# A change to a kernel

A Trainium2 kernel in Tile for eight cores. Each change is traced through the code before it is run; then its result is given, and at the end why.

## The inputs

From the reference program:

~~~python
kernel_name = 'mk_xattn_ffn_d1_seqx_r8_81a49a'
~~~

The reference program's inputs, by name, type and shape, before any split over the cores:

~~~text
x: bfloat16 [16, 128, 128]
ctx_1024: bfloat16 [16, 120, 128]
L0_xattn_Wq: bfloat16 [128, 128]
L0_xattn_bq: bfloat16 [128]
L0_xattn_Wk: bfloat16 [128, 128]
L0_xattn_bk: bfloat16 [128]
L0_xattn_Wv: bfloat16 [128, 128]
L0_xattn_bv: bfloat16 [128]
L0_ffn_Wqkv: bfloat16 [6, 128, 3072]
L0_ffn_q_scale: bfloat16 [6, 64]
L0_ffn_k_scale: bfloat16 [6, 64]
L0_ffn_Wo: bfloat16 [6, 1024, 128]
L0_ffn_ln_g: bfloat16 [6, 128]
L0_ffn_ln_b: bfloat16 [6, 128]
L0_ffn_W1: bfloat16 [6, 128, 682]
L0_ffn_b1: bfloat16 [6, 682]
L0_ffn_W2: bfloat16 [6, 341, 128]
L0_ffn_b2: bfloat16 [6, 128]
~~~

## The kernel

This version passes the check below.

~~~python
import numpy as np
import ml_dtypes
from concourse import mybir
F32 = mybir.dt.float32
BF = mybir.dt.bfloat16
AF = mybir.ActivationFunctionType
OP = mybir.AluOpType
DEPTH = 6
HEADS = 16
NB = 2
T = 128
D = 128
CTX = 120
DI = 341
NEG = -1.0e15
LN2 = 0.6931471805599453
def input_shard_spec():
    s = ("core_a", "core_b", "hbm")
    return {"x": (s, None, None), "ctx_1024": (s, None, None)}
def _rope_tables():
    half = np.arange(0, 64, 2, dtype=np.float32)
    inv_freq = (1.0 / 10000.0 ** (half / 64)).astype(np.float32)
    t = np.arange(T, dtype=np.float32)
    freqs = t[:, None] * inv_freq[None, :]
    freqs = np.concatenate([freqs, freqs], -1)
    base = (half + 0.4 * 64) / (1.4 * 64)
    power = (t - T // 2) / 16
    scale = base[None, :] ** power[:, None]
    scale = np.concatenate([scale, scale], -1)
    sgn = np.where(np.arange(64) < 32, -1.0, 1.0)[None, :]
    cos, sin = np.cos(freqs), np.sin(freqs)
    tabs = [8.0 * cos * scale, 8.0 * sin * scale * sgn, cos / scale, sin / scale * sgn]
    out = np.zeros((128, 4, T), np.float32)
    for i, a in enumerate(tabs):
        out[0:64, i] = a.T
        out[64:128, i] = a.T
    return out
def _consts_bf16():
    c = {}
    m = np.full((128, 128), -1.0 / 128, np.float32)
    m[np.arange(128), np.arange(128)] = 127.0 / 128
    c["center"] = m
    c["ones"] = np.full((128, 128), 1.0 / 128, np.float32)
    c["ident"] = np.eye(128, dtype=np.float32)
    z = np.zeros((128, 62), np.float32)
    z[0:64, 30] = 1.0
    z[64:128, 31] = 1.0
    c["hot"] = np.concatenate([z, np.zeros((128, 2), np.float32)], 1)
    ma = np.zeros((4, 32, 4, 2, 64), np.float32)
    mb = np.zeros((4, 32, 2, 4, 32), np.float32)
    for w in range(4):
        for h in range(HEADS):
            pair, par = h // 2, h % 2
            ma[w, h, w, pair // 4] = 1.0
            mb[w, h, par, pair % 4] = 1.0
    c["ma"] = ma.reshape(128, 512)
    c["mb"] = mb.reshape(128, 256)
    st = np.zeros((2, 64, 64), np.float32)
    k = np.arange(64)
    for i in range(32):
        st[:, i, :] = np.where((k >= i) & (k <= i + 32), 0.0, NEG)[None]
    st[:, 32, :] = np.where(k < 32, NEG, 0.0)[None]
    c["mst"] = st.reshape(128, 64)
    mv = np.zeros((2, 64, 4, 4, 32), np.float32)
    for i in range(32):
        mv[:, i, :, :, i] = 1.0
    mv[:, 32, 0, :, :] = 1.0
    c["mmv"] = mv.reshape(128, 512)
    names = list(c)
    offs, o = {}, 0
    for n in names:
        offs[n] = (o, c[n].shape[1])
        o += c[n].shape[1]
    return np.concatenate([c[n] for n in names], 1).astype(ml_dtypes.bfloat16), offs
def kernel(tc, ins, outs):
    nc = tc.nc
    out = outs[0]
    V, S, G, PE = nc.vector, nc.scalar, nc.gpsimd, nc.tensor
    cb_np, offs = _consts_bf16()
    cb_dram = nc.inline_tensor(cb_np, name="cb_const")
    rope_dram = nc.inline_tensor(_rope_tables().reshape(128, 512), name="rope_const")
    from contextlib import ExitStack
    with ExitStack() as es:
        cp = es.enter_context(tc.sbuf_pool(name="cp", bufs=1))
        wk = es.enter_context(tc.sbuf_pool(name="wk", bufs=2))
        pj = es.enter_context(tc.psum_pool(name="pj", bufs=3))
        ps = es.enter_context(tc.psum_pool(name="ps", bufs=1))
        xin = cp.tile([128, NB, D], BF, name="xin")
        nc.sync.dma_start(out=xin[:], in_=ins["x"][:, :, :].rearrange("b t d -> t b d"))
        cin = cp.tile([CTX, NB, D], BF, name="cin")
        nc.scalar.dma_start(out=cin[:], in_=ins["ctx_1024"][:, :, :].rearrange("b t d -> t b d"))
        cb = cp.tile([128, cb_np.shape[1]], BF, name="cb")
        nc.sync.dma_start(out=cb[:], in_=cb_dram[:, :])
        def C(n):
            o, l = offs[n]
            return cb[:, o : o + l]
        ident = C("ident")
        xw = cp.tile([128, 3, D], BF, name="xw")
        for i, n in enumerate(("Wq", "Wk", "Wv")):
            nc.scalar.dma_start(out=xw[:, i, :], in_=ins["L0_xattn_" + n][:, :])
        sv = cp.tile([64, 128], BF, name="sv")
        V.memset(sv[:], 0.0)
        for i, n in enumerate(("bq", "bk", "bv")):
            nc.sync.dma_start(out=sv[i : i + 1, :], in_=ins["L0_xattn_" + n].rearrange("(o d) -> o d", o=1))
        nc.sync.dma_start(out=sv[4:10, :], in_=ins["L0_ffn_ln_g"][:, :])
        nc.sync.dma_start(out=sv[10:16, :], in_=ins["L0_ffn_ln_b"][:, :])
        nc.sync.dma_start(out=sv[16:22, :], in_=ins["L0_ffn_b2"][:, :])
        for i, n in enumerate(("q_scale", "k_scale")):
            src = ins["L0_ffn_" + n]
            r = 24 + 12 * i
            dv = sv[r : r + 6, :].rearrange("p (a d) -> p a d", a=2)
            for a in range(2):
                nc.scalar.dma_start(out=dv[:, a, :], in_=src[:, :])
            dv = sv[r + 6 : r + 12, :].rearrange("p (a t d) -> p a t d", a=2, t=2)
            for a in range(2):
                nc.scalar.dma_start(out=dv[:, a, 0, :], in_=src[:, 32:64])
                nc.scalar.dma_start(out=dv[:, a, 1, :], in_=src[:, 0:32])
        rope = cp.tile([128, 4, T], F32, name="rope")
        nc.sync.dma_start(out=rope[:], in_=rope_dram[:, :].rearrange("p (a t) -> p a t", a=4))
        wqkv, wrot, wo, w1, w2, b1 = [], [], [], [], [], []
        for l in range(DEPTH):
            a = cp.tile([128, 3072], BF, name=f"wqkv{l}")
            nc.sync.dma_start(out=a[:], in_=ins["L0_ffn_Wqkv"][l, :, :])
            wqkv.append(a)
            a = cp.tile([128, 8, D], BF, name=f"wo{l}")
            nc.sync.dma_start(out=a[:], in_=ins["L0_ffn_Wo"][l, :, :].rearrange("(r p) n -> p r n", p=128))
            wo.append(a)
            a = cp.tile([128, 2, 384], BF, name=f"w1{l}")
            G.memset(a[:], 0.0)
            nc.sync.dma_start(out=a[:, :, 0:DI], in_=ins["L0_ffn_W1"][l, :, :].rearrange("p (g n) -> p g n", g=2))
            w1.append(a)
            a = cp.tile([128, 3, D], BF, name=f"w2{l}")
            G.memset(a[:], 0.0)
            nc.sync.dma_start(out=a[:, 0:2, :], in_=ins["L0_ffn_W2"][l, 0:256, :].rearrange("(r p) n -> p r n", p=128))
            nc.sync.dma_start(out=a[0 : DI - 256, 2, :], in_=ins["L0_ffn_W2"][l, 256:DI, :])
            w2.append(a)
            a = cp.tile([1, 2, 384], BF, name=f"b1{l}")
            G.memset(a[:], 0.0)
            nc.sync.dma_start(out=a[:, :, 0:DI], in_=ins["L0_ffn_b1"][l : l + 1, :].rearrange("p (g n) -> p g n", g=2))
            b1.append(a)
            a = cp.tile([128, 32, 2, 32], BF, name=f"wrot{l}")
            src = wqkv[l][:, 0:2048].rearrange("p (h t d) -> p h t d", t=2, d=32)
            for t in range(2):
                G.tensor_copy(a[:, :, t, :], src[:, :, 1 - t, :])
            wrot.append(a)
        onesr = cp.tile([1, T], BF, name="onesr")
        V.memset(onesr[:], 1.0)
        eps = cp.tile([128, 1], F32, name="eps")
        V.memset(eps[:], 1e-5)
        rb = cp.tile([128, 1], F32, name="rb")
        V.memset(rb[:], 10.0 * LN2)
        rlall = cp.tile([128, DEPTH, NB, 2, 2, 4], F32, name="rlall")
        kp, sqk, vsb, xs = [], [], [], []
        for b in range(NB):
            a = cp.tile([128, 8, 32 + T], BF, name=f"kp{b}")
            V.memset(a[:, :, 0:32], 0.0)
            kp.append(a)
            a = cp.tile([128, 8, 32 + T], BF, name=f"sqk{b}")
            V.memset(a[:, :, 0:32], 1.0)
            sqk.append(a)
            a = cp.tile([128, 4, 8, 65], BF, name=f"vsb{b}")
            G.memset(a[:], 0.0)
            G.memset(a[:, :, :, 64:65], 1.0)
            vsb.append(a)
            r = []
            for i in range(2):
                a = cp.tile([128, T], BF, name=f"xs{b}{i}")
                V.memset(a[:, 0:1], 0.0)
                r.append(a)
            xs.append(r)
        svp = ps.tile([128, 64], BF, name="svp", tag="sm", bufs=1)
        PE.transpose(svp[:], sv[:], ident[0:64, 0:64])
        svt = cp.tile([128, 64], F32, name="svt")
        V.tensor_copy(svt[:], svp[:])
        tabs = []
        for l in range(DEPTH):
            a = cp.tile([128, 4, T], BF, name=f"tab{l}")
            for i, r in enumerate((24, 30, 36, 42)):
                V.tensor_scalar(a[:, i, :], rope[:, i, :], svt[:, r + l : r + l + 1], None, op0=OP.mult)
            tabs.append(a)
        def ln(src_bf, dst, pre):
            xc = ps.tile([128, 2, T], F32, name=pre + "xc", tag="sm", bufs=1)
            PE.matmul(xc[:, 0, :], C("center"), src_bf, start=True, stop=True)
            sq = wk.tile([128, T], BF, name=pre + "sq", tag="lnsq")
            S.activation(sq[:], xc[:, 0, :], AF.Square)
            PE.matmul(xc[:, 1, :], C("ones"), sq[:], start=True, stop=True)
            lv = wk.tile([128, T], F32, name=pre + "lv", tag="lnlv")
            S.activation(lv[:], xc[:, 1, :], AF.Ln, bias=eps[:, 0:1])
            rs = wk.tile([128, T], F32, name=pre + "rs", tag="lnrs")
            S.activation(rs[:], lv[:], AF.Exp, scale=-0.5)
            V.tensor_tensor(dst, xc[:, 0, :], rs[:], op=OP.mult)
        def set_xs(b, i, y, x, bias):
            t = xs[b][i]
            if bias is None:
                V.tensor_tensor(t[0:64, :], y[0:64, :], x[0:64, :], op=OP.add)
                V.tensor_tensor(t[64:128, 1:T], y[64:128, 0 : T - 1], x[64:128, 0 : T - 1], op=OP.add)
            else:
                V.scalar_tensor_tensor(t[0:64, :], y[0:64, :], bias[0:64], x[0:64, :], op0=OP.add, op1=OP.add)
                V.scalar_tensor_tensor(
                    t[64:128, 1:T], y[64:128, 0 : T - 1], bias[64:128], x[64:128, 0 : T - 1], op0=OP.add, op1=OP.add
                )
            return t
        xcur = [None, None]
        xa = [None, None]
        def xattn(b):
            p = f"xa{b}"
            tp = pj.tile([128, 2, T], BF, name=p + "tp", tag="pj")
            PE.transpose(tp[:, 0, :], xin[:, b, :], ident)
            PE.transpose(tp[:, 1, 0:CTX], cin[:, b, :], ident[0:CTX, 0:CTX])
            xt = wk.tile([128, 2, T], BF, name=p + "xt", tag="xt")
            V.tensor_copy(xt[:, 0, :], tp[:, 0, :])
            V.tensor_copy(xt[:, 1, 0:CTX], tp[:, 1, 0:CTX])
            xn = wk.tile([128, T], BF, name=p + "xn", tag="xn")
            ln(xt[:, 0, :], xn[:], p)
            pr = pj.tile([128, 4, T], F32, name=p + "pr", tag="pj")
            PE.matmul(pr[:, 0, 0:CTX], xw[:, 1, :], xt[:, 1, 0:CTX], start=True, stop=True)
            PE.matmul(pr[0:CTX, 1, :], xt[:, 1, 0:CTX], xw[:, 2, :], start=True, stop=True)
            PE.matmul(pr[:, 2, :], xw[:, 0, :], xn[:], start=True, stop=True)
            qkT = wk.tile([128, 3, T], BF, name=p + "qkT", tag="qkT")
            V.tensor_scalar(qkT[:, 1, 0:CTX], pr[:, 0, 0:CTX], svt[:, 1:2], None, op0=OP.add)
            V.tensor_copy(qkT[0:CTX, 2, :], pr[0:CTX, 1, :])
            V.tensor_scalar(qkT[:, 0, :], pr[:, 2, :], svt[:, 0:1], None, op0=OP.add)
            sc = pj.tile([128, T], F32, name=p + "sc", tag="pj")
            PE.matmul(sc[:, 0:CTX], qkT[:, 0, :], qkT[:, 1, 0:CTX], start=True, stop=True)
            mx = wk.tile([128, 2], F32, name=p + "mx", tag="mx")
            V.tensor_reduce(mx[:, 0:1], sc[:, 0:CTX], axis=mybir.AxisListType.X, op=OP.max)
            isq = float(1.0 / np.sqrt(128.0))
            V.tensor_scalar(mx[:, 0:1], mx[:, 0:1], -isq, None, op0=OP.mult)
            ex = wk.tile([128, T], F32, name=p + "ex", tag="ex")
            S.activation(ex[:, 0:CTX], sc[:, 0:CTX], AF.Exp, bias=mx[:, 0:1], scale=isq, accum_out=mx[:, 1:2])
            V.reciprocal(mx[:, 1:2], mx[:, 1:2])
            pn = wk.tile([128, T], BF, name=p + "pn", tag="pn")
            V.tensor_scalar(pn[:, 0:CTX], ex[:, 0:CTX], mx[:, 1:2], None, op0=OP.mult)
            pt = pj.tile([128, T], BF, name=p + "pt", tag="pj")
            PE.transpose(pt[0:CTX, :], pn[:, 0:CTX], ident)
            pts = wk.tile([128, T], BF, name=p + "pts", tag="pts")
            V.tensor_copy(pts[0:CTX, :], pt[0:CTX, :])
            o = pj.tile([128, T], F32, name=p + "o", tag="pj")
            PE.matmul(o[:], qkT[0:CTX, 2, :], pts[0:CTX, :], start=True, stop=True)
            xaf = cp.tile([128, T], F32, name=p + "xaf")
            V.scalar_tensor_tensor(xaf[:], o[:], svt[:, 2:3], xt[:, 0, :], op0=OP.add, op1=OP.add)
            xab = wk.tile([128, T], BF, name=p + "xab", tag="xab")
            G.tensor_copy(xab[:], xaf[:])
            x0 = wk.tile([128, T], F32, name=p + "x0", tag=f"x{b}", bufs=3)
            ln(xab[:], x0[:], p + "b")
            t = xs[b][0]
            V.tensor_copy(t[0:64, :], x0[0:64, :])
            V.tensor_copy(t[64:128, 1:T], x0[64:128, 0 : T - 1])
            xa[b] = xaf
            xcur[b] = x0
        def attn(l, b):
            p = f"a{l}{b}"
            x_s = xs[b][0]
            W = wqkv[l]
            qp = wk.tile([128, 8, T], BF, name=p + "qp", tag="qp")
            kpt = kp[b]
            sqq = wk.tile([128, 8, T], BF, name=p + "sqq", tag="sqq")
            sqkt = sqk[b]
            for hg in range(2):
                for kq in range(2):
                    base = kq * 1024 + hg * 512
                    r0 = pj.tile([128, 4, T], F32, name=p + f"r{hg}{kq}", tag="pj")
                    r1 = pj.tile([128, 4, T], F32, name=p + f"s{hg}{kq}", tag="pj")
                    wr = wrot[l][:].rearrange("p h t d -> p (h t d)")
                    for j in range(4):
                        PE.matmul(r0[:, j, :], W[:, base + j * 128 : base + j * 128 + 128], x_s[:], start=True, stop=True)
                    for j in range(4):
                        PE.matmul(r1[:, j, :], wr[:, base + j * 128 : base + j * 128 + 128], x_s[:], start=True, stop=True)
                    raw = wk.tile([128, 4, T], BF, name=p + f"raw{hg}{kq}", tag="raw", bufs=3)
                    S.activation(raw[:], r0[:], AF.Copy)
                    pr = slice(hg * 4, hg * 4 + 4)
                    sqd = sqkt[:, pr, 32:] if kq else sqq[:, pr, :]
                    G.tensor_tensor(sqd, raw[:], raw[:], op=OP.mult)
                    m0 = wk.tile([128, 4, T], BF, name=p + f"m0{hg}{kq}", tag="m0", bufs=3)
                    m1 = wk.tile([128, 4, T], BF, name=p + f"m1{hg}{kq}", tag="m1", bufs=3)
                    tb = tabs[l]
                    c_ = tb[:, 2 * kq : 2 * kq + 1, :].to_broadcast([128, 4, T])
                    s_ = tb[:, 2 * kq + 1 : 2 * kq + 2, :].to_broadcast([128, 4, T])
                    V.tensor_tensor(m1[:], r1[:], s_, op=OP.mult)
                    V.tensor_tensor(m0[:], raw[:], c_, op=OP.mult)
                    dst = kpt[:, pr, 32:] if kq else qp[:, pr, :]
                    V.tensor_tensor(dst, m0[:], m1[:], op=OP.add)
            vt = vsb[b]
            for w in (1, 3):
                pv = pj.tile([128, 8, 64], F32, name=p + f"v{w}", tag="pj")
                for hg in range(2):
                    PE.matmul(
                        pv[hg * 64 : hg * 64 + 64].rearrange("p h d -> p (h d)"),
                        x_s[:, 32 * (w - 1) : 32 * (w + 1)],
                        W[:, 2048 + hg * 512 : 2048 + hg * 512 + 512],
                        start=True,
                        stop=True,
                    )
                S.activation(vt[:, w, :, 0:64], pv[:], AF.Copy)
            for hg in range(2):
                o = hg * 64
                nc.sync.dma_start(out=vt[o + 32 : o + 64, 0], in_=vt[o : o + 32, 1])
                nc.sync.dma_start(out=vt[o : o + 32, 2], in_=vt[o + 32 : o + 64, 1])
                nc.sync.dma_start(out=vt[o + 32 : o + 64, 2], in_=vt[o : o + 32, 3])
            sq = ps.tile([128, 96], F32, name=p + "sq", tag="sm", bufs=1)
            hot = C("hot")
            for pr in range(8):
                for w in range(4):
                    PE.matmul(
                        sq[32 * w : 32 * w + 32, 0:32],
                        hot[:, 30 - 2 * pr : 62 - 2 * pr],
                        sqq[:, pr, 32 * w : 32 * w + 32],
                        start=pr == 0,
                        stop=pr == 7,
                    )
            for pr in range(8):
                for w in range(4):
                    PE.matmul(
                        sq[32 * w : 32 * w + 32, 32:96],
                        hot[:, 30 - 2 * pr : 62 - 2 * pr],
                        sqkt[:, pr, 32 * w : 32 * w + 64],
                        start=pr == 0,
                        stop=pr == 7,
                    )
            sqs = wk.tile([128, 96], F32, name=p + "sqs", tag="sqs")
            V.tensor_scalar(sqs[:], sq[:], 1e-24, None, op0=OP.max)
            lnq = wk.tile([128, 96], F32, name=p + "lnq", tag="lnq")
            S.activation(lnq[:], sqs[:], AF.Ln, scale=float(2.0**20))
            rr = wk.tile([128, 96], BF, name=p + "rr", tag="rr")
            S.activation(rr[:], lnq[:], AF.Exp, scale=-0.5, bias=rb[:, 0:1])
            A = wk.tile([128, 8, 64], BF, name=p + "A", tag="A")
            V.tensor_tensor(
                A[:],
                C("ma").rearrange("p (a k) -> p a k", a=8),
                rr[:, 32:96].unsqueeze(1).to_broadcast([128, 8, 64]),
                op=OP.mult,
            )
            B = wk.tile([128, 8, 32], BF, name=p + "B", tag="B")
            V.tensor_tensor(
                B[:],
                C("mb").rearrange("p (a k) -> p a k", a=8),
                rr[:, 0:32].unsqueeze(1).to_broadcast([128, 8, 32]),
                op=OP.mult,
            )
            nsb = wk.tile([128, 4, 2, 128], F32, name=p + "nsb", tag="nsb")
            for wh in range(2):
                npm = pj.tile([128, 2, 256], F32, name=p + f"n{wh}", tag="pj")
                for w2 in range(2):
                    w = wh * 2 + w2
                    PE.matmul(
                        npm[:, w2, :],
                        A[:, 2 * w : 2 * w + 2, :].rearrange("p a k -> p (a k)"),
                        B[:].rearrange("p a k -> p (a k)"),
                        start=True,
                        stop=True,
                    )
                S.activation(
                    nsb[:, 2 * wh : 2 * wh + 2].rearrange("p w a c -> p w (a c)"), npm[:], AF.Copy
                )
            tt = wk.tile([128, 2, 512], F32, name=p + "tt", tag="tt")
            mst, mmv = C("mst"), C("mmv")
            for par in range(2):
                o = par * 64
                sp = ps.tile([128, 4, 4, 32], F32, name=p + f"sp{par}", tag="S", bufs=2)
                for hg in range(2):
                    PE.matmul(
                        sp[hg * 64 : hg * 64 + 64].rearrange("p w q i -> p (w q i)"),
                        mst[o : o + 64, :],
                        mmv[o : o + 64, :],
                        start=True,
                        stop=False,
                    )
                for w in range(4):
                    for q in range(4):
                        for hg in range(2):
                            pr = hg * 4 + q
                            PE.matmul(
                                sp[hg * 64 : hg * 64 + 64, w, q, :],
                                kpt[o : o + 64, pr, 32 * w : 32 * w + 64],
                                qp[o : o + 64, pr, 32 * w : 32 * w + 32],
                                start=False,
                                stop=(w == 3 and q == 3),
                            )
                V.tensor_tensor(
                    tt[:, par, :].rearrange("p (w c) -> p w c", w=4),
                    sp[:].rearrange("p w q i -> p w (q i)"),
                    nsb[:, :, par, :],
                    op=OP.mult,
                )
            P = wk.tile([128, 2, 4, 4, 32], BF, name=p + "P", tag="P")
            S.activation(P[:].rearrange("p a w q i -> p a (w q i)"), tt[:], AF.Exp)
            on = wk.tile([128, 2, 2, 4, 64], BF, name=p + "on", tag="on")
            for hg in range(2):
                o = hg * 64
                op_ = ps.tile([128, 2, 512], F32, name=p + f"o{hg}", tag="O", bufs=1)
                ov = op_[:, :, 0:260].rearrange("p c (h e) -> p c h e", h=4)
                for h8 in range(8):
                    q, par = h8 // 2, h8 % 2
                    for w in range(4):
                        PE.matmul(
                            ov[32 * w : 32 * w + 32, h8 // 4, h8 % 4, :],
                            P[o : o + 64, par, w, q, :],
                            vt[o : o + 64, w, h8, :],
                            start=True,
                            stop=True,
                        )
                rl = rlall[:, l, b, hg]
                V.reciprocal(rl, ov[:, :, :, 64])
                V.tensor_tensor(
                    on[:, hg], ov[:, :, :, 0:64], rl.unsqueeze(3).to_broadcast([128, 2, 4, 64]), op=OP.mult
                )
            otp = pj.tile([128, 8, T], BF, name=p + "otp", tag="pj")
            onf = on[:].rearrange("p a c h d -> p (a c h d)")
            for j in range(8):
                PE.transpose(otp[:, j, :], onf[:, j * 128 : j * 128 + 128], ident)
            ots = wk.tile([128, 8, T], BF, name=p + "ots", tag="ots")
            V.tensor_copy(ots[:], otp[:])
            y = ps.tile([128, T], F32, name=p + "y", tag="sm", bufs=1)
            for j in range(8):
                PE.matmul(y[:], wo[l][:, j, :], ots[:, j, :], start=j == 0, stop=j == 7)
            set_xs(b, 1, y, xcur[b], None)
            x1 = wk.tile([128, T], F32, name=p + "x1", tag=f"x{b}", bufs=3)
            V.tensor_tensor(x1[:], y[:], xcur[b][:], op=OP.add)
            xcur[b] = x1
        def ffn(l, b):
            p = f"f{l}{b}"
            x_s = xs[b][1]
            xn = wk.tile([128, T], BF, name=p + "xn", tag="xn")
            ln(x_s[:], xn[:], p)
            xg = wk.tile([128, T], BF, name=p + "xg", tag="xg")
            V.tensor_scalar(xg[:], xn[:], svt[:, 4 + l : 5 + l], svt[:, 10 + l : 11 + l], op0=OP.mult, op1=OP.add)
            hp = []
            for g in (1, 0):
                h = pj.tile([128, 3, T], F32, name=p + f"h{g}", tag="pj")
                for c in range(3):
                    PE.matmul(h[:, c, :], w1[l][:, g, c * 128 : c * 128 + 128], xg[:], start=True, stop=False)
                    PE.matmul(h[:, c, :], b1[l][:, g, c * 128 : c * 128 + 128], onesr[:], start=False, stop=True)
                hp.append(h)
            gl = wk.tile([128, 3, T], BF, name=p + "gl", tag="gl")
            S.activation(gl[:], hp[0][:], AF.Gelu)
            u = wk.tile([128, 3, T], BF, name=p + "u", tag="u")
            V.tensor_tensor(u[:], hp[1][:], gl[:], op=OP.mult)
            y = ps.tile([128, T], F32, name=p + "y", tag="sm", bufs=1)
            for c in range(3):
                PE.matmul(y[:], w2[l][:, c, :], u[:, c, :], start=c == 0, stop=c == 2)
            bias = svt[:, 16 + l : 17 + l]
            if l < DEPTH - 1:
                set_xs(b, 0, y, xcur[b], bias)
            x2 = wk.tile([128, T], F32, name=p + "x2", tag=f"x{b}", bufs=3)
            V.scalar_tensor_tensor(x2[:], y[:], bias, xcur[b][:], op0=OP.add, op1=OP.add)
            xcur[b] = x2
        S.preload_act_table_set("natural_log_exp_and_others")
        for b in range(NB):
            xattn(b)
        for l in range(DEPTH):
            for b in range(NB):
                attn(l, b)
            for b in range(NB):
                ffn(l, b)
        mine = cp.tile([128, NB, D], BF, name="mine")
        every = cp.tile([128, 8, NB * D], BF, name="every")
        fp = pj.tile([128, NB, T], BF, name="fp", tag="pj")
        for b in range(NB):
            xo = wk.tile([128, T], BF, name=f"xo{b}", tag="xo")
            V.tensor_tensor(xo[:], xcur[b][:], xa[b][:], op=OP.add)
            PE.transpose(fp[:, b, :], xo[:], ident)
        V.tensor_copy(mine[:], fp[:])
        with tc.collective(replica_groups=[list(range(8))], shared_outs=[every[:]], sems=1) as cc:
            (recv,) = cc.sems
            cc.remote_dma_broadcast_einops(
                every[:], mine[:].rearrange("p b d -> p (b d)"), remote_sem=recv, repeat="R p f -> S p R f"
            )
            cc.wait_inc(recv, 16, acquire=[every[:]])
        nc.sync.dma_start(
            out=out[:, :, :].rearrange("b t d -> t b d"),
            in_=every[:].rearrange("p r (b d) -> p (r b) d", b=NB),
        )
~~~

## The check

Each version is built for the chip and then run in the instruction-level simulator with its race detector on. The run must end, and the outputs must be finite and agree with the reference within bounds. A version can fail by a data race, a semaphore race, a deadlock, NaN or inf, wrong values, a read of memory that it has not written, or a refusal by the build. The simulator fills memory that was never written with NaN and refuses most reads of bytes that still belong to an earlier tile. Tile gives a tile its slot at its first write; tiles of one tag take their slots in the order in which the code first writes them, while other ready work may be reordered; a deadlock over slots is found when the kernel is built.

## Change 1, to the kernel above

~~~diff
--- before.py
+++ after.py
@@ -83,8 +83,11 @@
     with ExitStack() as es:
         cp = es.enter_context(tc.sbuf_pool(name="cp", bufs=1))
         wk = es.enter_context(tc.sbuf_pool(name="wk", bufs=2))
-        pj = es.enter_context(tc.psum_pool(name="pj", bufs=3))
-        ps = es.enter_context(tc.psum_pool(name="ps", bufs=1))
+        pp = es.enter_context(tc.psum_pool(name="pp", bufs=4))
+        def pt_(b, shape, dtype, name):
+            return pp.tile(shape, dtype, name=name, tag=f"ps{b}", bufs=4)
+        def wt_(b, shape, dtype, name, tag, bufs=1):
+            return wk.tile(shape, dtype, name=name, tag=f"{tag}_{b}", bufs=bufs)
         xin = cp.tile([128, NB, D], BF, name="xin")
         nc.sync.dma_start(out=xin[:], in_=ins["x"][:, :, :].rearrange("b t d -> t b d"))
         cin = cp.tile([CTX, NB, D], BF, name="cin")
@@ -98,51 +101,51 @@
         xw = cp.tile([128, 3, D], BF, name="xw")
         for i, n in enumerate(("Wq", "Wk", "Wv")):
             nc.scalar.dma_start(out=xw[:, i, :], in_=ins["L0_xattn_" + n][:, :])
-        sv = cp.tile([64, 128], BF, name="sv")
+        sv = cp.tile([22, 128], BF, name="sv")
         V.memset(sv[:], 0.0)
         for i, n in enumerate(("bq", "bk", "bv")):
             nc.sync.dma_start(out=sv[i : i + 1, :], in_=ins["L0_xattn_" + n].rearrange("(o d) -> o d", o=1))
         nc.sync.dma_start(out=sv[4:10, :], in_=ins["L0_ffn_ln_g"][:, :])
         nc.sync.dma_start(out=sv[10:16, :], in_=ins["L0_ffn_ln_b"][:, :])
         nc.sync.dma_start(out=sv[16:22, :], in_=ins["L0_ffn_b2"][:, :])
-        for i, n in enumerate(("q_scale", "k_scale")):
-            src = ins["L0_ffn_" + n]
-            r = 24 + 12 * i
-            dv = sv[r : r + 6, :].rearrange("p (a d) -> p a d", a=2)
-            for a in range(2):
-                nc.scalar.dma_start(out=dv[:, a, :], in_=src[:, :])
-            dv = sv[r + 6 : r + 12, :].rearrange("p (a t d) -> p a t d", a=2, t=2)
-            for a in range(2):
-                nc.scalar.dma_start(out=dv[:, a, 0, :], in_=src[:, 32:64])
-                nc.scalar.dma_start(out=dv[:, a, 1, :], in_=src[:, 0:32])
+        sq2 = cp.tile([12, 2, 128], BF, name="sq2")
+        nc.scalar.dma_start(out=sq2[0:6, 0, 0:64], in_=ins["L0_ffn_q_scale"][:, :])
+        nc.scalar.dma_start(out=sq2[6:12, 0, 0:64], in_=ins["L0_ffn_k_scale"][:, :])
+        V.tensor_copy(sq2[:, 0, 64:128], sq2[:, 0, 0:64])
+        sq2v = sq2[:].rearrange("p a (g t d) -> p a g t d", g=2, t=2)
+        for t in range(2):
+            V.tensor_copy(sq2v[:, 1, :, t, :], sq2v[:, 0, :, 1 - t, :])
         rope = cp.tile([128, 4, T], F32, name="rope")
         nc.sync.dma_start(out=rope[:], in_=rope_dram[:, :].rearrange("p (a t) -> p a t", a=4))
         wqkv, wrot, wo, w1, w2, b1 = [], [], [], [], [], []
         for l in range(DEPTH):
-            a = cp.tile([128, 3072], BF, name=f"wqkv{l}")
-            nc.sync.dma_start(out=a[:], in_=ins["L0_ffn_Wqkv"][l, :, :])
-            wqkv.append(a)
-            a = cp.tile([128, 8, D], BF, name=f"wo{l}")
-            nc.sync.dma_start(out=a[:], in_=ins["L0_ffn_Wo"][l, :, :].rearrange("(r p) n -> p r n", p=128))
-            wo.append(a)
             a = cp.tile([128, 2, 384], BF, name=f"w1{l}")
-            G.memset(a[:], 0.0)
-            nc.sync.dma_start(out=a[:, :, 0:DI], in_=ins["L0_ffn_W1"][l, :, :].rearrange("p (g n) -> p g n", g=2))
+            G.memset(a[:, :, DI:384], 0.0)
             w1.append(a)
             a = cp.tile([128, 3, D], BF, name=f"w2{l}")
-            G.memset(a[:], 0.0)
-            nc.sync.dma_start(out=a[:, 0:2, :], in_=ins["L0_ffn_W2"][l, 0:256, :].rearrange("(r p) n -> p r n", p=128))
-            nc.sync.dma_start(out=a[0 : DI - 256, 2, :], in_=ins["L0_ffn_W2"][l, 256:DI, :])
+            G.memset(a[64:128, 2, :], 0.0)
             w2.append(a)
             a = cp.tile([1, 2, 384], BF, name=f"b1{l}")
-            G.memset(a[:], 0.0)
-            nc.sync.dma_start(out=a[:, :, 0:DI], in_=ins["L0_ffn_b1"][l : l + 1, :].rearrange("p (g n) -> p g n", g=2))
+            G.memset(a[:, :, DI:384], 0.0)
             b1.append(a)
-            a = cp.tile([128, 32, 2, 32], BF, name=f"wrot{l}")
+            wqkv.append(cp.tile([128, 3072], BF, name=f"wqkv{l}"))
+            wo.append(cp.tile([128, 8, D], BF, name=f"wo{l}"))
+            wrot.append(cp.tile([128, 32, 2, 32], BF, name=f"wrot{l}"))
+        for l in range(DEPTH):
+            nc.sync.dma_start(out=wqkv[l][:], in_=ins["L0_ffn_Wqkv"][l, :, :])
+            nc.sync.dma_start(out=wo[l][:], in_=ins["L0_ffn_Wo"][l, :, :].rearrange("(r p) n -> p r n", p=128))
+            nc.sync.dma_start(out=w1[l][:, :, 0:DI], in_=ins["L0_ffn_W1"][l, :, :].rearrange("p (g n) -> p g n", g=2))
+            nc.sync.dma_start(
+                out=w2[l][:, 0:2, :], in_=ins["L0_ffn_W2"][l, 0:256, :].rearrange("(r p) n -> p r n", p=128)
+            )
+            nc.sync.dma_start(out=w2[l][0 : DI - 256, 2, :], in_=ins["L0_ffn_W2"][l, 256:DI, :])
+            nc.sync.dma_start(out=b1[l][:, :, 0:DI], in_=ins["L0_ffn_b1"][l : l + 1, :].rearrange("p (g n) -> p g n", g=2))
+        def prep(l):
             src = wqkv[l][:, 0:2048].rearrange("p (h t d) -> p h t d", t=2, d=32)
             for t in range(2):
-                G.tensor_copy(a[:, :, t, :], src[:, :, 1 - t, :])
-            wrot.append(a)
+                G.tensor_copy(wrot[l][:, :, t, :], src[:, :, 1 - t, :])
+            for i, r in enumerate((24, 36, 30, 42)):
+                V.tensor_scalar(tabs[l][:, i, :], rope[:, i, :], svt[:, r + l : r + l + 1], None, op0=OP.mult)
         onesr = cp.tile([1, T], BF, name="onesr")
         V.memset(onesr[:], 1.0)
         eps = cp.tile([128, 1], F32, name="eps")
@@ -159,7 +162,7 @@
             V.memset(a[:, :, 0:32], 1.0)
             sqk.append(a)
             a = cp.tile([128, 4, 8, 65], BF, name=f"vsb{b}")
-            G.memset(a[:], 0.0)
+            G.memset(a[:, 0], 0.0)
             G.memset(a[:, :, :, 64:65], 1.0)
             vsb.append(a)
             r = []
@@ -168,25 +171,23 @@
                 V.memset(a[:, 0:1], 0.0)
                 r.append(a)
             xs.append(r)
-        svp = ps.tile([128, 64], BF, name="svp", tag="sm", bufs=1)
-        PE.transpose(svp[:], sv[:], ident[0:64, 0:64])
-        svt = cp.tile([128, 64], F32, name="svt")
-        V.tensor_copy(svt[:], svp[:])
-        tabs = []
-        for l in range(DEPTH):
-            a = cp.tile([128, 4, T], BF, name=f"tab{l}")
-            for i, r in enumerate((24, 30, 36, 42)):
-                V.tensor_scalar(a[:, i, :], rope[:, i, :], svt[:, r + l : r + l + 1], None, op0=OP.mult)
-            tabs.append(a)
-        def ln(src_bf, dst, pre):
-            xc = ps.tile([128, 2, T], F32, name=pre + "xc", tag="sm", bufs=1)
+        svp = pt_(0, [128, 48], BF, "svp")
+        PE.transpose(svp[:, 0:22], sv[:], ident[0:22, 0:22])
+        PE.transpose(svp[:, 24:36], sq2[:, 0, :], ident[0:12, 0:12])
+        PE.transpose(svp[:, 36:48], sq2[:, 1, :], ident[0:12, 0:12])
+        svt = cp.tile([128, 48], F32, name="svt")
+        V.tensor_copy(svt[:, 0:22], svp[:, 0:22])
+        V.tensor_copy(svt[:, 24:48], svp[:, 24:48])
+        tabs = [cp.tile([128, 4, T], BF, name=f"tab{l}") for l in range(DEPTH)]
+        def ln(b, src_bf, dst, pre):
+            xc = pt_(b, [128, 2, T], F32, pre + "xc")
             PE.matmul(xc[:, 0, :], C("center"), src_bf, start=True, stop=True)
-            sq = wk.tile([128, T], BF, name=pre + "sq", tag="lnsq")
+            sq = wt_(b, [128, T], BF, pre + "sq", "lnsq")
             S.activation(sq[:], xc[:, 0, :], AF.Square)
             PE.matmul(xc[:, 1, :], C("ones"), sq[:], start=True, stop=True)
-            lv = wk.tile([128, T], F32, name=pre + "lv", tag="lnlv")
+            lv = wt_(b, [128, T], F32, pre + "lv", "lnlv")
             S.activation(lv[:], xc[:, 1, :], AF.Ln, bias=eps[:, 0:1])
-            rs = wk.tile([128, T], F32, name=pre + "rs", tag="lnrs")
+            rs = wt_(b, [128, T], F32, pre + "rs", "lnrs")
             S.activation(rs[:], lv[:], AF.Exp, scale=-0.5)
             V.tensor_tensor(dst, xc[:, 0, :], rs[:], op=OP.mult)
         def set_xs(b, i, y, x, bias):
@@ -204,45 +205,45 @@
         xa = [None, None]
         def xattn(b):
             p = f"xa{b}"
-            tp = pj.tile([128, 2, T], BF, name=p + "tp", tag="pj")
+            tp = pt_(b, [128, 2, T], BF, p + "tp")
             PE.transpose(tp[:, 0, :], xin[:, b, :], ident)
             PE.transpose(tp[:, 1, 0:CTX], cin[:, b, :], ident[0:CTX, 0:CTX])
-            xt = wk.tile([128, 2, T], BF, name=p + "xt", tag="xt")
+            xt = wt_(b, [128, 2, T], BF, p + "xt", "xt")
             V.tensor_copy(xt[:, 0, :], tp[:, 0, :])
             V.tensor_copy(xt[:, 1, 0:CTX], tp[:, 1, 0:CTX])
-            xn = wk.tile([128, T], BF, name=p + "xn", tag="xn")
-            ln(xt[:, 0, :], xn[:], p)
-            pr = pj.tile([128, 4, T], F32, name=p + "pr", tag="pj")
+            xn = wt_(b, [128, T], BF, p + "xn", "xn")
+            ln(b, xt[:, 0, :], xn[:], p)
+            pr = pt_(b, [128, 4, T], F32, p + "pr")
             PE.matmul(pr[:, 0, 0:CTX], xw[:, 1, :], xt[:, 1, 0:CTX], start=True, stop=True)
             PE.matmul(pr[0:CTX, 1, :], xt[:, 1, 0:CTX], xw[:, 2, :], start=True, stop=True)
             PE.matmul(pr[:, 2, :], xw[:, 0, :], xn[:], start=True, stop=True)
-            qkT = wk.tile([128, 3, T], BF, name=p + "qkT", tag="qkT")
+            qkT = wt_(b, [128, 3, T], BF, p + "qkT", "qkT")
             V.tensor_scalar(qkT[:, 1, 0:CTX], pr[:, 0, 0:CTX], svt[:, 1:2], None, op0=OP.add)
             V.tensor_copy(qkT[0:CTX, 2, :], pr[0:CTX, 1, :])
             V.tensor_scalar(qkT[:, 0, :], pr[:, 2, :], svt[:, 0:1], None, op0=OP.add)
-            sc = pj.tile([128, T], F32, name=p + "sc", tag="pj")
+            sc = pt_(b, [128, T], F32, p + "sc")
             PE.matmul(sc[:, 0:CTX], qkT[:, 0, :], qkT[:, 1, 0:CTX], start=True, stop=True)
-            mx = wk.tile([128, 2], F32, name=p + "mx", tag="mx")
+            mx = wt_(b, [128, 2], F32, p + "mx", "mx")
             V.tensor_reduce(mx[:, 0:1], sc[:, 0:CTX], axis=mybir.AxisListType.X, op=OP.max)
             isq = float(1.0 / np.sqrt(128.0))
             V.tensor_scalar(mx[:, 0:1], mx[:, 0:1], -isq, None, op0=OP.mult)
-            ex = wk.tile([128, T], F32, name=p + "ex", tag="ex")
+            ex = wt_(b, [128, T], F32, p + "ex", "ex")
             S.activation(ex[:, 0:CTX], sc[:, 0:CTX], AF.Exp, bias=mx[:, 0:1], scale=isq, accum_out=mx[:, 1:2])
             V.reciprocal(mx[:, 1:2], mx[:, 1:2])
-            pn = wk.tile([128, T], BF, name=p + "pn", tag="pn")
+            pn = wt_(b, [128, T], BF, p + "pn", "pn")
             V.tensor_scalar(pn[:, 0:CTX], ex[:, 0:CTX], mx[:, 1:2], None, op0=OP.mult)
-            pt = pj.tile([128, T], BF, name=p + "pt", tag="pj")
+            pt = pt_(b, [128, T], BF, p + "pt")
             PE.transpose(pt[0:CTX, :], pn[:, 0:CTX], ident)
-            pts = wk.tile([128, T], BF, name=p + "pts", tag="pts")
+            pts = wt_(b, [128, T], BF, p + "pts", "pts")
             V.tensor_copy(pts[0:CTX, :], pt[0:CTX, :])
-            o = pj.tile([128, T], F32, name=p + "o", tag="pj")
+            o = pt_(b, [128, T], F32, p + "o")
             PE.matmul(o[:], qkT[0:CTX, 2, :], pts[0:CTX, :], start=True, stop=True)
             xaf = cp.tile([128, T], F32, name=p + "xaf")
             V.scalar_tensor_tensor(xaf[:], o[:], svt[:, 2:3], xt[:, 0, :], op0=OP.add, op1=OP.add)
-            xab = wk.tile([128, T], BF, name=p + "xab", tag="xab")
+            xab = wt_(b, [128, T], BF, p + "xab", "xab")
             G.tensor_copy(xab[:], xaf[:])
-            x0 = wk.tile([128, T], F32, name=p + "x0", tag=f"x{b}", bufs=3)
-            ln(xab[:], x0[:], p + "b")
+            x0 = wt_(b, [128, T], F32, p + "x0", f"x{b}", bufs=3)
+            ln(b, xab[:], x0[:], p + "b")
             t = xs[b][0]
             V.tensor_copy(t[0:64, :], x0[0:64, :])
             V.tensor_copy(t[64:128, 1:T], x0[64:128, 0 : T - 1])
@@ -252,27 +253,27 @@
             p = f"a{l}{b}"
             x_s = xs[b][0]
             W = wqkv[l]
-            qp = wk.tile([128, 8, T], BF, name=p + "qp", tag="qp")
+            qp = wt_(b, [128, 8, T], BF, p + "qp", "qp")
             kpt = kp[b]
-            sqq = wk.tile([128, 8, T], BF, name=p + "sqq", tag="sqq")
+            sqq = wt_(b, [128, 8, T], BF, p + "sqq", "sqq")
             sqkt = sqk[b]
             for hg in range(2):
                 for kq in range(2):
                     base = kq * 1024 + hg * 512
-                    r0 = pj.tile([128, 4, T], F32, name=p + f"r{hg}{kq}", tag="pj")
-                    r1 = pj.tile([128, 4, T], F32, name=p + f"s{hg}{kq}", tag="pj")
+                    r0 = pt_(b, [128, 4, T], F32, p + f"r{hg}{kq}")
+                    r1 = pt_(b, [128, 4, T], F32, p + f"s{hg}{kq}")
                     wr = wrot[l][:].rearrange("p h t d -> p (h t d)")
                     for j in range(4):
                         PE.matmul(r0[:, j, :], W[:, base + j * 128 : base + j * 128 + 128], x_s[:], start=True, stop=True)
                     for j in range(4):
                         PE.matmul(r1[:, j, :], wr[:, base + j * 128 : base + j * 128 + 128], x_s[:], start=True, stop=True)
-                    raw = wk.tile([128, 4, T], BF, name=p + f"raw{hg}{kq}", tag="raw", bufs=3)
+                    raw = wt_(b, [128, 4, T], BF, p + f"raw{hg}{kq}", "raw", bufs=3)
                     S.activation(raw[:], r0[:], AF.Copy)
                     pr = slice(hg * 4, hg * 4 + 4)
                     sqd = sqkt[:, pr, 32:] if kq else sqq[:, pr, :]
                     G.tensor_tensor(sqd, raw[:], raw[:], op=OP.mult)
-                    m0 = wk.tile([128, 4, T], BF, name=p + f"m0{hg}{kq}", tag="m0", bufs=3)
-                    m1 = wk.tile([128, 4, T], BF, name=p + f"m1{hg}{kq}", tag="m1", bufs=3)
+                    m0 = wt_(b, [128, 4, T], BF, p + f"m0{hg}{kq}", "m0", bufs=3)
+                    m1 = wt_(b, [128, 4, T], BF, p + f"m1{hg}{kq}", "m1", bufs=3)
                     tb = tabs[l]
                     c_ = tb[:, 2 * kq : 2 * kq + 1, :].to_broadcast([128, 4, T])
                     s_ = tb[:, 2 * kq + 1 : 2 * kq + 2, :].to_broadcast([128, 4, T])
@@ -282,7 +283,7 @@
                     V.tensor_tensor(dst, m0[:], m1[:], op=OP.add)
             vt = vsb[b]
             for w in (1, 3):
-                pv = pj.tile([128, 8, 64], F32, name=p + f"v{w}", tag="pj")
+                pv = pt_(b, [128, 8, 64], F32, p + f"v{w}")
                 for hg in range(2):
                     PE.matmul(
                         pv[hg * 64 : hg * 64 + 64].rearrange("p h d -> p (h d)"),
@@ -297,7 +298,7 @@
                 nc.sync.dma_start(out=vt[o + 32 : o + 64, 0], in_=vt[o : o + 32, 1])
                 nc.sync.dma_start(out=vt[o : o + 32, 2], in_=vt[o + 32 : o + 64, 1])
                 nc.sync.dma_start(out=vt[o + 32 : o + 64, 2], in_=vt[o : o + 32, 3])
-            sq = ps.tile([128, 96], F32, name=p + "sq", tag="sm", bufs=1)
+            sq = pt_(b, [128, 96], F32, p + "sq")
             hot = C("hot")
             for pr in range(8):
                 for w in range(4):
@@ -317,29 +318,29 @@
                         start=pr == 0,
                         stop=pr == 7,
                     )
-            sqs = wk.tile([128, 96], F32, name=p + "sqs", tag="sqs")
+            sqs = wt_(b, [128, 96], F32, p + "sqs", "sqs")
             V.tensor_scalar(sqs[:], sq[:], 1e-24, None, op0=OP.max)
-            lnq = wk.tile([128, 96], F32, name=p + "lnq", tag="lnq")
+            lnq = wt_(b, [128, 96], F32, p + "lnq", "lnq")
             S.activation(lnq[:], sqs[:], AF.Ln, scale=float(2.0**20))
-            rr = wk.tile([128, 96], BF, name=p + "rr", tag="rr")
+            rr = wt_(b, [128, 96], BF, p + "rr", "rr")
             S.activation(rr[:], lnq[:], AF.Exp, scale=-0.5, bias=rb[:, 0:1])
-            A = wk.tile([128, 8, 64], BF, name=p + "A", tag="A")
+            A = wt_(b, [128, 8, 64], BF, p + "A", "A")
             V.tensor_tensor(
                 A[:],
                 C("ma").rearrange("p (a k) -> p a k", a=8),
                 rr[:, 32:96].unsqueeze(1).to_broadcast([128, 8, 64]),
                 op=OP.mult,
             )
-            B = wk.tile([128, 8, 32], BF, name=p + "B", tag="B")
+            B = wt_(b, [128, 8, 32], BF, p + "B", "B")
             V.tensor_tensor(
                 B[:],
                 C("mb").rearrange("p (a k) -> p a k", a=8),
                 rr[:, 0:32].unsqueeze(1).to_broadcast([128, 8, 32]),
                 op=OP.mult,
             )
-            nsb = wk.tile([128, 4, 2, 128], F32, name=p + "nsb", tag="nsb")
+            nsb = wt_(b, [128, 4, 2, 128], F32, p + "nsb", "nsb")
             for wh in range(2):
-                npm = pj.tile([128, 2, 256], F32, name=p + f"n{wh}", tag="pj")
+                npm = pt_(b, [128, 2, 256], F32, p + f"n{wh}")
                 for w2 in range(2):
                     w = wh * 2 + w2
                     PE.matmul(
@@ -352,11 +353,11 @@
                 S.activation(
                     nsb[:, 2 * wh : 2 * wh + 2].rearrange("p w a c -> p w (a c)"), npm[:], AF.Copy
                 )
-            tt = wk.tile([128, 2, 512], F32, name=p + "tt", tag="tt")
+            tt = wt_(b, [128, 2, 512], F32, p + "tt", "tt")
             mst, mmv = C("mst"), C("mmv")
             for par in range(2):
                 o = par * 64
-                sp = ps.tile([128, 4, 4, 32], F32, name=p + f"sp{par}", tag="S", bufs=2)
+                sp = pt_(b, [128, 4, 4, 32], F32, p + f"sp{par}")
                 for hg in range(2):
                     PE.matmul(
                         sp[hg * 64 : hg * 64 + 64].rearrange("p w q i -> p (w q i)"),
@@ -382,81 +383,87 @@
                     nsb[:, :, par, :],
                     op=OP.mult,
                 )
-            P = wk.tile([128, 2, 4, 4, 32], BF, name=p + "P", tag="P")
+            P = wt_(b, [128, 2, 4, 4, 32], BF, p + "P", "P")
             S.activation(P[:].rearrange("p a w q i -> p a (w q i)"), tt[:], AF.Exp)
-            on = wk.tile([128, 2, 2, 4, 64], BF, name=p + "on", tag="on")
+            on = wt_(b, [128, 2, 2, 4, 64], BF, p + "on", "on")
             for hg in range(2):
                 o = hg * 64
-                op_ = ps.tile([128, 2, 512], F32, name=p + f"o{hg}", tag="O", bufs=1)
-                ov = op_[:, :, 0:260].rearrange("p c (h e) -> p c h e", h=4)
-                for h8 in range(8):
-                    q, par = h8 // 2, h8 % 2
-                    for w in range(4):
-                        PE.matmul(
-                            ov[32 * w : 32 * w + 32, h8 // 4, h8 % 4, :],
-                            P[o : o + 64, par, w, q, :],
-                            vt[o : o + 64, w, h8, :],
-                            start=True,
-                            stop=True,
-                        )
-                rl = rlall[:, l, b, hg]
-                V.reciprocal(rl, ov[:, :, :, 64])
-                V.tensor_tensor(
-                    on[:, hg], ov[:, :, :, 0:64], rl.unsqueeze(3).to_broadcast([128, 2, 4, 64]), op=OP.mult
-                )
-            otp = pj.tile([128, 8, T], BF, name=p + "otp", tag="pj")
+                for c in range(2):
+                    ov = pt_(b, [128, 4, 65], F32, p + f"o{hg}{c}")
+                    for h4 in range(4):
+                        h8 = c * 4 + h4
+                        q, par = h8 // 2, h8 % 2
+                        for w in range(4):
+                            PE.matmul(
+                                ov[32 * w : 32 * w + 32, h4, :],
+                                P[o : o + 64, par, w, q, :],
+                                vt[o : o + 64, w, h8, :],
+                                start=True,
+                                stop=True,
+                            )
+                    rl = rlall[:, l, b, hg, c]
+                    V.reciprocal(rl, ov[:, :, 64])
+                    V.tensor_tensor(
+                        on[:, hg, c], ov[:, :, 0:64], rl.unsqueeze(2).to_broadcast([128, 4, 64]), op=OP.mult
+                    )
+            otp = pt_(b, [128, 8, T], BF, p + "otp")
             onf = on[:].rearrange("p a c h d -> p (a c h d)")
             for j in range(8):
                 PE.transpose(otp[:, j, :], onf[:, j * 128 : j * 128 + 128], ident)
-            ots = wk.tile([128, 8, T], BF, name=p + "ots", tag="ots")
+            ots = wt_(b, [128, 8, T], BF, p + "ots", "ots")
             V.tensor_copy(ots[:], otp[:])
-            y = ps.tile([128, T], F32, name=p + "y", tag="sm", bufs=1)
+            y = pt_(b, [128, T], F32, p + "y")
             for j in range(8):
                 PE.matmul(y[:], wo[l][:, j, :], ots[:, j, :], start=j == 0, stop=j == 7)
             set_xs(b, 1, y, xcur[b], None)
-            x1 = wk.tile([128, T], F32, name=p + "x1", tag=f"x{b}", bufs=3)
+            x1 = wt_(b, [128, T], F32, p + "x1", f"x{b}", bufs=3)
             V.tensor_tensor(x1[:], y[:], xcur[b][:], op=OP.add)
             xcur[b] = x1
         def ffn(l, b):
             p = f"f{l}{b}"
             x_s = xs[b][1]
-            xn = wk.tile([128, T], BF, name=p + "xn", tag="xn")
-            ln(x_s[:], xn[:], p)
-            xg = wk.tile([128, T], BF, name=p + "xg", tag="xg")
+            xn = wt_(b, [128, T], BF, p + "xn", "xn")
+            ln(b, x_s[:], xn[:], p)
+            xg = wt_(b, [128, T], BF, p + "xg", "xg")
             V.tensor_scalar(xg[:], xn[:], svt[:, 4 + l : 5 + l], svt[:, 10 + l : 11 + l], op0=OP.mult, op1=OP.add)
             hp = []
             for g in (1, 0):
-                h = pj.tile([128, 3, T], F32, name=p + f"h{g}", tag="pj")
+                h = pt_(b, [128, 3, T], F32, p + f"h{g}")
                 for c in range(3):
                     PE.matmul(h[:, c, :], w1[l][:, g, c * 128 : c * 128 + 128], xg[:], start=True, stop=False)
                     PE.matmul(h[:, c, :], b1[l][:, g, c * 128 : c * 128 + 128], onesr[:], start=False, stop=True)
                 hp.append(h)
-            gl = wk.tile([128, 3, T], BF, name=p + "gl", tag="gl")
-            S.activation(gl[:], hp[0][:], AF.Gelu)
-            u = wk.tile([128, 3, T], BF, name=p + "u", tag="u")
+            gl = wt_(b, [128, 3, T], BF, p + "gl", "gl")
+            gi = S.activation(gl[:], hp[0][:], AF.Gelu)
+            with tc.issue_after(gi.ins):
+                S.preload_act_table_set("natural_log_exp_and_others")
+            u = wt_(b, [128, 3, T], BF, p + "u", "u")
             V.tensor_tensor(u[:], hp[1][:], gl[:], op=OP.mult)
-            y = ps.tile([128, T], F32, name=p + "y", tag="sm", bufs=1)
+            y = pt_(b, [128, T], F32, p + "y")
             for c in range(3):
                 PE.matmul(y[:], w2[l][:, c, :], u[:, c, :], start=c == 0, stop=c == 2)
             bias = svt[:, 16 + l : 17 + l]
             if l < DEPTH - 1:
                 set_xs(b, 0, y, xcur[b], bias)
-            x2 = wk.tile([128, T], F32, name=p + "x2", tag=f"x{b}", bufs=3)
+            x2 = wt_(b, [128, T], F32, p + "x2", f"x{b}", bufs=3)
             V.scalar_tensor_tensor(x2[:], y[:], bias, xcur[b][:], op0=OP.add, op1=OP.add)
             xcur[b] = x2
         S.preload_act_table_set("natural_log_exp_and_others")
         for b in range(NB):
             xattn(b)
+        prep(0)
         for l in range(DEPTH):
             for b in range(NB):
                 attn(l, b)
+            if l + 1 < DEPTH:
+                prep(l + 1)
             for b in range(NB):
                 ffn(l, b)
         mine = cp.tile([128, NB, D], BF, name="mine")
         every = cp.tile([128, 8, NB * D], BF, name="every")
-        fp = pj.tile([128, NB, T], BF, name="fp", tag="pj")
+        fp = pt_(0, [128, NB, T], BF, "fp")
         for b in range(NB):
-            xo = wk.tile([128, T], BF, name=f"xo{b}", tag="xo")
+            xo = wt_(b, [128, T], BF, f"xo{b}", "xo")
             V.tensor_tensor(xo[:], xcur[b][:], xa[b][:], op=OP.add)
             PE.transpose(fp[:, b, :], xo[:], ident)
         V.tensor_copy(mine[:], fp[:])
~~~

### Trace

1. The hunks in order.
 - Pools: `pj` and `ps` become one PSUM pool `pp` with tags `ps0` and `ps1`, 4 slots each. `wt_` gives each `wk` tag one copy per batch, with `bufs=1` by default.
 - `sv` shrinks to 22 rows. New `sq2` `[12, 2, 128]` holds the scales and their half-swapped copies.
 - - Weights: memsets cover only the pads of `w1` and `b1`, and rows 64..127 of plane 2 of `w2`. The loads move to a second loop. `prep(l)` fills `wrot[l]` and `tabs[l]`.
 - `vsb`: the zero memset covers only window 0.
 - `svp`/`svt` become 48 columns from three transposes. `tabs` is only allocated there.
 - `ln`, `xattn`, `attn`, `ffn`: tiles go to per-batch tags. `raw`, `m0`, `m1` and `x` keep `bufs=3`.
 - `op_` (two banks) becomes two `ov` tiles `[128, 4, 65]`.
 - `ffn` adds a table preload after Gelu. `prep(0)` precedes the layers and `prep(l + 1)` sits between attention and ffn. `fp` uses `ps0`.

2. PSUM space. Among the largest tiles are `[128, 4, T]` F32 = 2048 B and `otp`, 8·128·2 = 2048 B. `ov` is 4·65·4 = 1040 B. Each slot is one bank, so 4 + 4 = 8 banks, exactly the eight that the Trainium skill's PSUM page gives per partition. It fits.

3. Scales: do the columns still match? `sq2` row 0..5 is q and 6..11 is k. `V.tensor_copy(sq2[:, 0, 64:128], sq2[:, 0, 0:64])` doubles the row, and the loop over `t` writes half t of plane 1 from half 1 − t of plane 0. Transposes land at columns 24:36 (q 24..29, k 30..35) and 36:48 (swapped q 36..41, swapped k 42..47). The order `(24, 36, 30, 42)` gives q, swapped q, k, swapped k, which is the sequence of the rope tables. The output starts are bytes 0, 48 and 72 with counts 22, 12 and 12: whole words throughout.

4. Are columns 22, 23 of `svt` ever read? `svp` and `svt` skip them. Reads are 0..2, 4+l up to 9, 10+l up to 15, 16+l up to 21, and r+l from 24 to 47. Nobody reads the gap.

5. Weight pads. `w1` memset covers 341:384 and its DMA 0:341. `b1` is alike. `w2`: the memset covers rows 64..127 of plane 2, then the DMA writes rows 0..84; rows 64..84 are written twice in code order, which Tile orders as a write after write. Rows 85..127 stay zero. Every byte that the matmuls read has a writer.

6. `vsb` without the full zero. Windows 1 and 3 get columns 0:64 on all 128 partitions from `S.activation(vt[:, w, :, 0:64], ...)`; column 64 is the ones memset. Window 2 gets rows o..o+31 and o+32..o+63 by DMA with all 65 columns, for o = 0 and 64. Window 0 gets rows o+32..o+63 by DMA, and rows o..o+31 keep the memset. No unwritten byte remains.

7. `prep`. `attn(0, *)` follows `prep(0)`; `attn(3, *)` follows `prep(3)`, called after the attention of layer 2; the last is `prep(5)` in layer 4. `wrot[l]` has all 32·2·32 elements written, and `tabs[l]` all four planes. `svt` and `tabs` are bound before the first call.

8. Slots: could the four of a tag lock up? In `ffn` the tag sees xc, h1, h0, y; xc ends before `xg` is made, and y is the fourth. In `attn` each pair r0, r1 is released by the Copy and the `m1` multiply. The two `sp`, four `ov`, `otp` and `y` each have a reader that depends only on earlier tiles. With `bufs=1`, `xt` lives until `xaf`, with no second `xt` of that batch. `xn` of `ffn` is read by `xg` before the next layer. `x` needs two live tiles of three. No cycle is found.

9. `ov` indices. h8 = 4c + h4 reproduces h8 // 4 and h8 % 4. `rlall[:, l, b, hg, c]` is `[128, 4]`, as is `ov[:, :, 64]`. Every matmul is closed with start and stop, so `has_written` clearing costs no partial sum.

10. SBUF space. `raw`, `m0`, `m1` are 1024 B each with `bufs=3`, now for two batches: 9216 B more. Does the total still fit? Bytes per partition, `cp` first.
 - xin 512, cin 512, cb 1792·2 = 3584, xw 768, sv 256, sq2 512, rope 2048: 8192.
 - Per layer: w1 1536, w2 768, b1 1536, wqkv 6144, wo 2048, wrot 4096, tab 1024 = 17152; six layers 102912. Running 111104.
 - onesr 256, eps 4, rb 4, rlall 768: 112136.
 - kp 5120, sqk 5120, vsb 8320, xs 1024: 131720.
 - svt 192, xaf 1024, mine 512, every 4096: 137544.

11. `wk`, one batch.
 - lnsq 256, lnlv 512, lnrs 512, xt 512, xn 256, qkT 768, mx 8, ex 512, pn 256, pts 256, xab 256: 4104.
 - x 1536, qp 2048, sqq 2048, raw/m0/m1 9216: 18952.
 - sqs 384, lnq 384, rr 192, A 1024, B 512, nsb 4096, tt 4096: 29640.
 - P 2048, on 2048, ots 2048, xg 256, gl 768, u 768, xo 256: 37832.
 Two batches: 75664.

12. Total 137544 + 75664 = 213208 B, a little more with padding of eps, rb and mx. The Trainium skill's SBUF page gives 224 KiB active less 16 KiB of DMA scratch, about 208 KiB = 212992 B. The total is over by 216 B. The version before: `sv` 256, no `sq2`, `svt` 256 gives `cp` 137096; `wk` 75664 − 9216 = 66448; together 203544 B, which fits. Tiles on few partitions, such as `b1`, still reserve their bytes on all 128, so none of these can be discounted.

13. Gelu preload: `tc.issue_after(gi.ins)` only queues a table load behind the Gelu on ScalarE. It touches no tile.

14. Weighing. The values, coverage and slots close. The one place that does not is SBUF space: 213208 B against 212992 B, independent of schedule and met while building. The margin is small and the limit is stated as approximate, so some doubt remains. The forecast is that the build refuses the kernel for lack of SBUF.

Verdict before the run: the build refuses it (chance of passing: 27 in 100).

### Result

The version was refused by the build.

~~~text
ValueError: Not enough space for pool "wk" with 73.9375 kb per partition, max_allocated=0 in MemoryType.SB. There was 73.46875 kb per partition left
Pool allocated at kernel.py:98
~~~

## Trying a fix

Step 12 found this SBUF shortage. `wk` asks for 73.9375 kb with 73.46875 kb left: 480 B short, where the trace, without padding, had 216 B. Setting the per-batch `m0` to `bufs=2` frees 2048 B; both its accesses are adjacent VectorE instructions.

~~~diff
--- before.py
+++ after.py
@@ -273,5 +273,5 @@
                     sqd = sqkt[:, pr, 32:] if kq else sqq[:, pr, :]
                     G.tensor_tensor(sqd, raw[:], raw[:], op=OP.mult)
-                    m0 = wt_(b, [128, 4, T], BF, p + f"m0{hg}{kq}", "m0", bufs=3)
+                    m0 = wt_(b, [128, 4, T], BF, p + f"m0{hg}{kq}", "m0", bufs=2)
                     m1 = wt_(b, [128, 4, T], BF, p + f"m1{hg}{kq}", "m1", bufs=3)
                     tb = tabs[l]
~~~

`wk` falls by 2048 B to 71.9375 kb, under the 73.46875 kb left. Each `m0` is read only by the add that closes its own iteration, so the slot's release depends on nothing later and two slots cannot lock up. No value changes. The remaining risk is a fault that the refusal hid, chiefly in the Gelu preload under `tc.issue_after` or the four PSUM slots per batch; the trace found none. Chance of passing: 87 in 100.

The patched version passed the check.

The run confirms that 2048 B suffice: the build goes through, no second fault shows, and 1568 B stay free. The patch cures the shortage in the simulator check; it was not run on a chip. It gives up one of three `m0` slots per batch; taking one slot of `m1` or `raw` per batch would free the same number of bytes.

## Why change 1 failed

A tag reserves `bufs` slots of its largest tile whether or not they are in use at once, and all SBUF pools open at once must together fit one partition. The first half is the tile pool's rule; the second shows in the build's refusal and agrees with the Trainium skill's roughly 208 KiB usable on its SBUF page. Before the change both batches shared one set of three slots for `raw`, `m0` and `m1`, which kept the pool within the space. The change gives each batch its own three slots of each, 9216 B more, and `wk` no longer fits beside `cp`.

On a chip. The build refuses this version, so no program exists and nothing reaches a chip.

The trace in hindsight. The forecast was right, for the right cause. Steps 10 to 12 decided it; their unpadded tile sums recount correctly.

Step 12 is false in "The total is over by 216 B": the build was 480 B short. Padding `eps`, `rb` and both `mx` tiles adds 104 B. The other 160 B lie in the limit: padded `cp` of 137600 plus the 75232 B left gives 212832 B, not 212992. What takes those 160 B is not printed, so the step rested on an approximate limit, as step 14 admitted.

The result settles the doubt over the margin. The patched version shows that values, coverage and slots hold in the simulator with two `m0` slots per batch.

To carry over. When shared tile tags are split per batch, multiply every tag that keeps its old `bufs` by the number of batches, and add all SBUF pools open at once in bytes, with each tile padded to a multiple of 32 B. A total only a few hundred bytes under the roughly 208 KiB limit is not settled by this sum.
